# A change to a kernel

A Trainium2 kernel in raw Bass. Each change is traced through the code before it is run; then its result is given, and at the end why.

## The inputs

From the reference program:

~~~python
kernel_name = 'mk_gnn_preln_d4_gnn_r8_937a58'
~~~

The reference program's inputs, by name, type and shape:

~~~text
x: float32 [6250, 128]
src: int32 [100000]
dst: int32 [100000]
edge_attr_3: float32 [100000, 3]
edge_attr_50: float32 [100000, 50]
edge_attr_64: float32 [100000, 64]
edge_weight: float32 [100000]
L0_gnn_W_lin: float32 [128, 128]
L0_gnn_b_lin: float32 [128]
L0_gnn_W_att: float32 [256, 4]
L0_gnn_b_att: float32 [4]
L1_gnn_Wdesc: float32 [128, 64]
L1_gnn_Wi: float32 [128, 128]
L1_gnn_bi: float32 [128]
L1_gnn_Wj: float32 [128, 128]
L1_gnn_bj: float32 [128]
L1_gnn_Wri1: float32 [3, 128, 128]
L1_gnn_bri1: float32 [3, 128]
L1_gnn_Wri2: float32 [3, 128, 128]
L1_gnn_bri2: float32 [3, 128]
L1_gnn_Wd: float32 [128, 128]
L1_gnn_bd: float32 [128]
L1_gnn_u: float32 [128]
L1_gnn_Wra1: float32 [2, 128, 128]
L1_gnn_bra1: float32 [2, 128]
L1_gnn_Wra2: float32 [2, 128, 128]
L1_gnn_bra2: float32 [2, 128]
L2_gnn_msg_w: float32 [256, 128]
L2_gnn_msg_b: float32 [128]
L2_gnn_msg_g: float32 [128]
L2_gnn_msg_beta: float32 [128]
L2_gnn_upd_w: float32 [256, 128]
L2_gnn_upd_b: float32 [128]
L2_gnn_upd_g: float32 [128]
L2_gnn_upd_beta: float32 [128]
L2_gnn_gate_w: float32 [128, 1]
L2_gnn_gate_b: float32 [1]
L3_gnn_mlp_w1: float32 [128, 50]
L3_gnn_mlp_b1: float32 [128]
L3_gnn_mlp_w2: float32 [128, 128]
L3_gnn_mlp_b2: float32 [128]
L3_gnn_lin1_w: float32 [128, 128]
L3_gnn_lin2_w: float32 [128, 128]
L3_gnn_lin2_b: float32 [128]
~~~

## The kernel

This version passes the check below. Parts that the changes do not touch are left out, as marked.

~~~python
from contextlib import ExitStack
import concourse.bass as bass
from concourse import mybir
ALU = mybir.AluOpType
ACT = mybir.ActivationFunctionType
F32 = mybir.dt.float32
BF16 = mybir.dt.bfloat16
F16 = mybir.dt.float16
I32 = mybir.dt.int32
AX = mybir.AxisListType.X
P = 128
N = 6250
# ... lines 13 to 15 left out
GT = 8
T = 784
EP = T * P
PAD_KEY = NP - 1
SLOTS = T + NB - 1
G = 4
STEPS = SLOTS // G
TSTEPS = T // G
KEEP = 16
KEPT0 = 20
H = 128
HEADS = 4
A50, A64, A3 = 50, 64, 3
# ... lines 29 to 32 left out
RING = 8
# ... lines 34 to 36 left out
DROW = 132
AW = H + 1
# ... lines 39 to 42 left out
SEC = 448
NSEC = NP // SEC
WIDE = 2 * SEC
NW = NP // WIDE
# ... lines 47 to 53 left out
BANK = 512
# ... lines 55 to 61 left out
        self.i, self.half, self.par, self.fourth, self.quad, self.ring = i, half, par, fourth, quad, ring
# ... lines 63 to 71 left out
    def wait(self, back=0):
        self.until(self.done - back)
# ... lines 74 to 77 left out
def run_steps(eng, chain, stages, n, unroll=2):
    lag = max(t[1] for t in stages)
    total = max(t[1] + (t[3] if len(t) > 3 else n) for t in stages)
    first = max(lag + 2, 2)
    while unroll and (n - first) % unroll:
        first += 1
    def one(r, k=None):
        for t in stages:
            c, size = r - t[1], (t[2] if len(t) > 2 else 1)
            if c % size or (k is None and not 0 <= c < (t[3] if len(t) > 3 else n)):
                continue
            steps = []
            for i in range(c, c + size):
                if k is None:
                    steps.append(Step(i, i // 2, i % 2, i // 4, i % 4, i % RING, i // RING))
                else:
                    steps.append(Step(unroll * k + i, (unroll // 2) * k + i // 2, i % 2, (unroll // 4) * k + i // 4,
                                      i % 4, i % RING, (unroll // RING) * k + i // RING))
            t[0](steps if size > 1 else steps[0])
    if not unroll or n < first + 2 * unroll:
        for r in range(total):
            one(r)
        return
    for r in range(first):
        one(r)
    rounds = (n - first) // unroll
    for u in range(unroll):
        before = chain.done
        one(first + u)
        chain.per = chain.per + chain.done - before if u else chain.done - before
    first += unroll
    with eng.Fori(0, rounds - 1) as k:
        chain.loop = k
        start = chain.done
        for u in range(unroll):
            one(first + u, k)
        assert chain.done - start == chain.per
    chain.loop = None
    chain.done = start + chain.per * (rounds - 1)
    for r in range(n, total):
        one(r)
def wait_step(eng, sem, st, back=0):
    v = st.i + (1 - back)
    if isinstance(v, int) and v <= 0:
        return
    eng.wait_ge(sem, v)
# ... lines 124 to 141 left out
def dram(kn, name, shape, dt=F32):
    return kn.nc.dram_tensor(name, shape, dt, kind="Internal").ap()
def phase(kn, name, build, psums=(), sbufs=(), sems=(), pairs=()):
    nc = kn.nc
    with ExitStack() as ctx:
        res, used = {}, []
        for n, shape, dt in psums:
            res[n] = ctx.enter_context(nc.psum_tensor(f"{name}_{n}", shape, dt))
        for n, shape, dt in sbufs:
            res[n] = ctx.enter_context(nc.sbuf_tensor(f"{name}_{n}", shape, dt))
        for n in sems:
            res[n] = nc.alloc_semaphore(f"{name}_{n}")
            used.append(res[n])
        for n in pairs:
            res[n] = [nc.alloc_semaphore(f"{name}_{n}{j}") for j in range(2)]
            used += res[n]
        bodies = build(res)
        own = {n: nc.alloc_semaphore(f"{name}_{n}_own") for n in bodies}
        used += list(own.values())
        with nc.Block() as block:
            for eng_name, body in bodies.items():
                def run(eng, body=body, sem=own[eng_name]):
                    body(eng, Chain(eng, sem))
                {"sync": block.sync, "tensor": block.tensor, "vector": block.vector,
                 "scalar": block.scalar, "gpsimd": block.gpsimd}[eng_name](run)
        nc.clear_and_free_semaphores(used)
        nc.all_engine_barrier()
def setup(kn, ctx):
    nc = kn.nc
    def sb(name, shape, dt=F32):
        return ctx.enter_context(nc.sbuf_tensor(name, shape, dt))
    kn.X = sb("x_nodes", [P, NB, H])
    kn.ident = sb("ident", [P, P])
    kn.identb = sb("identb", [P, P], BF16)
    kn.ones = sb("ones", [P, P])
    kn.iota = sb("iota", [P, P])
    kn.iotab = sb("iotab", [P, P], BF16)
    kn.pcol = sb("pcol", [P, 1])
    kn.zero1 = sb("zero1", [P, 1])
    kn.half1 = sb("half1", [P, 1])
    kn.cap1 = sb("cap1", [P, 1])
    kn.eps1 = sb("eps1", [P, 1])
    kn.hp1 = sb("half_pi", [P, 1])
    kn.softcols = sb("softcols", [P, 2])
    kn.start = sb("start", [P, 2, NB])
    kn.count = sb("count", [P, 2, NB])
    kn.slot_reg = sb("slot_reg", [P, SLOTS], I32)
    kn.kept_reg = sb("kept_reg", [P, SLOTS], I32)
    kn.cols = sb("columns", [P, 4, SLOTS])
    kn.local = kn.cols[:, :, :].rearrange("p (q c) s -> p q c s", c=2)[:, :, 1, :]
    kn.wt = kn.cols[:, 0, :]
    kn.src_of = kn.cols[:, 2, :].bitcast(I32)
    kn.W = sb("k_weights", [P, len(MATS), H])
    kn.V = sb("k_vectors", [P, len(VECS)])
    kn.R = sb("k_rows", [P, len(ROWS), H])
    kn.tab0 = sb("table", [P, NB * TW])
    kn.TB = kn.tab0[:, 0:NB * H].rearrange("p (b h) -> p b h", h=H)
    kn.sjt = sb("sj_parts", [P, 3, HEADS, NB], BF16)
    kn.node_ld = nc.alloc_semaphore("node_ld")
    kn.low_st = nc.alloc_semaphore("low_st")
    kn.cut = sb("k_cut", [P, SLOTS])
    kn.first = kn.cut[:, 0:8 * NB].rearrange("p (b k) -> p b k", k=8)
    kn.first_at = sb("first_at", [P, NB], I32)
def node_buffers(kn, ctx):
    def sb(name, shape, dt=F32):
        return ctx.enter_context(kn.nc.sbuf_tensor(name, shape, dt))
    kn.dst_of = sb("k_dst_of", [P, T], I32)
    kn.both = sb("both", [P, 2 * NB * AW])
    kn.sums0 = kn.both[:, 0:NB * AW]
    kn.Hn = kn.sums0[:, 0:NB * H].rearrange("p (b h) -> p b h", h=H)
    kn.odd = kn.both[:, NB * AW:]
    kn.AC = kn.odd[:, 0:NB * H].rearrange("p (b h) -> p b h", h=H)
    kn.gate = sb("gate", [P, NB])
def flat(kn, t):
    return t[:, :, :].rearrange("p b h -> p (b h)")
def constants(kn):
    def sb(name, shape, dt):
        return kn.keys_ctx.enter_context(kn.nc.sbuf_tensor(name, shape, dt))
    ins = kn.ins
    kn.lo_rows = dram(kn, "lo_rows", (2, EP), F16)
    kn.before = sb("before", [P, P], F32)
    kn.beforeh, kn.penh, kn.identh, kn.onesh, kn.iotah = (
        sb(n, [P, P], F16) for n in ("beforeh", "penh", "identh", "onesh", "iotah"))
    kn.twiceh = sb("twiceh", [P, P], F16)
    kn.tile_counts = sb("tile_counts", [P, GT * NB], F32)
    kn.tile_base = sb("tile_base", [P, 2, GT * NB], F16)
    kn.kin = sb("kin", [P, 2, T], I32)
    kn.klh = sb("klh", [P, 2, T], F16)
    kn.khh = sb("khh", [P, 2, T], F16)
    kn.klf = sb("klf", [P, T], F32)
    kn.linb = sb("linb", [P, 2, T], F16)
    def build(r):
# ... lines 234 to 269 left out
        def sync(e, ch):
# ... lines 271 to 279 left out
            e.dma_start(kn.R[:, :, :].rearrange("p r h -> p (r h)"),
                        ins["rows"].to_broadcast([P, len(ROWS) * H])).then_inc(kn.node_ld, 16)
# ... lines 282 to 285 left out
    phase(kn, "const", build, sbufs=[("ii", [P, P], I32), ("ip", [P, 1], I32), ("lin", [P, 2, T], I32),
                                     ("a", [P, 2, T], I32), ("b", [P, 2, T], I32), ("c", [P, 2, T], I32)],
          sems=["ready", "pad", "ld", "lo"])
# ... lines 289 to 296 left out
def front(kn):
# ... lines 298 to 301 left out
    kn.firsts = dram(kn, "firsts", (EP, 8))
    def build(r):
        def vector(e, ch):
# ... lines 305 to 310 left out
            def center():
                rows = (mat(kn, "msg_top"), mat(kn, "msg_bottom"), row(kn, "msg_b"))
# ... lines 313 to 335 left out
            for i in range(total):
# ... lines 337 to 342 left out
                if i < n:
# ... lines 344 to 346 left out
                    spread_high(kn, e, r["hi"][:, i % 2, :, :, :], r["steps"], i).then_inc(r["hot"], 1)
# ... lines 348 to 376 left out
        def tensor(e, ch):
            for i in range(total):
# ... lines 379 to 399 left out
                if b is not None:
# ... lines 401 to 403 left out
                    e.transpose(r["pA"][:, 0:P], r["hb"][:, b % 2, :], kn.ident[:, :]).then_inc(r["turned"], 1)
                if i < n:
                    e.wait_ge(r["hot"], i + 1)
# ... lines 407 to 411 left out
        def scalar(e, ch):
# ... lines 413 to 415 left out
            for i in range(first, total):
                b = turn_of.get(i - 6)
                if b is not None:
# ... lines 419 to 421 left out
                    e.activation(r["xlT"][:, b % 2, :], r["pC"][:, 0:P], ACT.Copy).then_inc(r["xlT_ok"], 1)
                b = turn_of.get(i - 2)
                if b is not None:
                    e.wait_ge(r["turned"], b + 1)
                    if b > 1:
                        e.wait_ge(r["lin_ok"], b - 1)
                    e.activation(r["hT"][:, b % 2, :], r["pA"][:, 0:P], ACT.Copy).then_inc(r["hT_ok"], 1)
                b = turn_of.get(i)
                if b is not None:
                    if b > 1:
                        e.wait_ge(r["turned"], b - 1)
# ... lines 433 to 441 left out
    phase(kn, "front", build, psums=[(m, [P, BANK], F32) for m in ("hs", "hd", "pA", "pB", "pC", "pD")],
          sbufs=[("los", [P, 2, P, GT], F16), ("hi", [P, 2, 2, NB, GT], F16), ("steps", [P, P, GT], F16),
# ... lines 444 to 447 left out
          sems=["zero_ok", "zeroed", "var_ok", "std", "scales", "hot", "pe", "normed", "turned", "hT_ok",
                "lin_ok", "xl_ok", "xl_turned", "xlT_ok", "att_ok", "s_ok"])
def offsets(kn):
    half = SLOTS // 2
    nt = -(-T // P)
    def build(r):
        def tensor(e, ch):
# ... lines 455 to 460 left out
            e.matmul(r["small"][:, 3 * NB:4 * NB], kn.ones[:, :], r["group"][:, :], start=True, stop=True,
                     skip_group_check=True).then_inc(r["sums"], 1)
# ... lines 463 to 471 left out
        def vector(e, ch):
# ... lines 473 to 478 left out
            e.wait_ge(r["sums"], 1)
# ... lines 480 to 516 left out
            rows = r["row"][:, :, :].rearrange("p t b -> p (t b)")
# ... lines 518 to 535 left out
    phase(kn, "offsets", build, psums=[("small", [P, 512], F32), ("tiles", [P, 2, 2, 512], F32)],
               sbufs=[("is", [P, SLOTS], I32), ("s", [P, SLOTS], F32), ("last", [P, nt], F32), ("tot", [P, 2 * NB], F32),
# ... lines 538 to 541 left out
               sems=["grouped", "sums", "iota", "less", "counted"])
def sort(kn):
# ... lines 544 to 546 left out
    kn.by_src_rec = dram(kn, "src_records", (EP, P))
    def bank(st, u):
        return ((1, 2, 0, 2) if st.par else (0, 1, 2, 0))[u]
    def build(r):
        def sync(e, ch):
            def load_rows(st):
                wait_step(e, r["turned"], st, 2)
# ... lines 554 to 564 left out
        def vector(e, ch):
# ... lines 566 to 575 left out
            def hot(st):
                wait_step(e, r["placed"], st, 4)
                both_hot(kn, e, r["ohhi"][:, st.quad, :, :, :], st.i).then_inc(r["hot"], 1)
                wait_load(e, r["ld"], st, 2)
                rows = r["rows"][:, st.par, :, :]
                ch(e.tensor_scalar(r["ohTs"][:, st.quad, :], rows[:, 1, :], kn.pcol[:, 0:1], None, ALU.is_equal))
                e.tensor_scalar(r["ohTd"][:, st.quad, :], rows[:, 0, :], kn.pcol[:, 0:1], None, ALU.is_equal
                                ).then_inc(r["turned"], 1)
            def score(st, u):
                e.wait_ge(r["looked"], st.i * 4 + (u + 1))
                e.tensor_tensor(r["prod"][:, 2 * u:2 * u + 2, :, :],
                                r["sj"][:, bank(st, u), 0:2 * wide].rearrange("p (t k b) -> p t k b", t=2, k=HEADS),
                                r["ohhi"][:, st.quad, 0, 2 * u:2 * u + 2, :].unsqueeze(2).to_broadcast([P, 2, HEADS, NB]),
                                ALU.mult).then_inc(r["scored"], 1)
# ... lines 590 to 616 left out
        def scalar(e, ch):
# ... lines 618 to 626 left out
            def wide_hot(st):
                wait_step(e, r["turned"], st)
                wait_step(e, r["ranked"], st, 2)
                e.activation(r["ohTf"][:, st.par, :], r["ohTs"][:, st.quad, :], ACT.Copy).then_inc(r["widened"], 1)
# ... lines 631 to 635 left out
            def keys(st):
                wait_quad(e, r, "rec_ld", st, 1)
                e.activation(r["rec"][:, st.quad, :, W_DST:W_SRC + 1].rearrange("p t q -> p q t"),
                             kn.kin[:, :, bass.ds(st.i * GT, GT)], ACT.Copy).then_inc(r["keyed"], 1)
            run_steps(e, ch, [(wide_hot, 1), (low, 0), (keys, 2), (mask, 1)], n, 0)
            ch.wait()
        def tensor(e, ch):
            def prefix(st):
                wait_step(e, r["hot"], st)
                wait_step(e, r["low"], st)
                if not isinstance(st.i, int) or st.i:
# ... lines 647 to 653 left out
            def same(st):
                wait_step(e, r["turned"], st)
# ... lines 656 to 663 left out
            def rank(st):
# ... lines 665 to 668 left out
                for j in range(GT):
                    out, at = r["rank"][:, j * NB:(j + 1) * NB], slice(j * P, (j + 1) * P)
# ... lines 671 to 675 left out
            def drank(st):
                wait_step(e, r["hot"], st)
# ... lines 678 to 685 left out
            def look(st, u):
                v = st.i * 4 + (((-2, -1, 0, 2) if st.par else (-1, -1, 0, 1))[u])
                if not isinstance(v, int) or v > 0:
                    e.wait_ge(r["scored"], v)
                for i in range(2):
                    t = r["ohTd"][:, st.quad, (2 * u + i) * P:(2 * u + i + 1) * P]
                    for part in range(3):
                        ins = e.matmul(r["sj"][:, bank(st, u), i * wide:(i + 1) * wide], t,
# ... lines 694 to 702 left out
            run_steps(e, ch, [(prefix, 1), (same, 1), (late, 3), (rank, 2), (drank, 2), (early, 2)], n, 0)
        def gpsimd(e, ch):
# ... lines 705 to 709 left out
                    e.indirect_dma_start(kn.by_src_rec[:, :],
                                         bass.IndirectOffsetOnAxis(ap=r["idx"][:, st.quad, j:j + 1], axis=0),
                                         r["rec"][:, st.quad, j, :], None).then_inc(r[f"sent{st.quad}"], 16)
            run_steps(e, ch, [(send, 0)], n, 0)
            for j in range(4):
                e.wait_ge(r[f"sent{j}"], 16 * GT * (-(-(n - j) // 4)))
        return dict(sync=sync, vector=vector, scalar=scalar, tensor=tensor, gpsimd=gpsimd)
    phase(kn, "sort", build, psums=[("same", [P, 2, 4, P], F32), ("prefix", [P, BANK], F32),
                                    ("rank", [P, BANK], F32), ("drank", [P, BANK], F32),
                                    ("sj", [P, 3, BANK], F32)],
               sbufs=[("rows", [P, 2, 2, GT * P], F16), ("rec", [P, 4, GT, P], F32), ("ohlo", [P, 2, GT, P], F16),
                      ("ohhi", [P, 4, 2, GT, NB], F16), ("ohTs", [P, 4, GT * P], F16), ("ohTd", [P, 4, GT * P], BF16),
                      ("ohTf", [P, 2, GT * P], F32), ("dist", [P, GT, P], F16), ("mask", [P, 2, GT, P], F16), ("pick", [P, 2, GT, NB], F32),
                      ("prod", [P, GT, HEADS, NB], F32), ("idx", [P, 4, GT], I32), ("pos", [P, 2, GT], F32), ("upto", [P, 4, GT, NB], F32)],
               sems=["cleared", "bumped", "hot", "low", "widened", "turned", "prefixed", "same_done", "masked", "ranked", "dranked",
                     "taken", "dtaken", "looked", "scored", "placed", "keyed"]
                    + [f"{m}{j}" for m in ("rec_ld", "sent") for j in range(4)],
               pairs=["ld"])
def mat(kn, name, rows=P):
    return kn.W[0:rows, MATS.index(name), :]
def vec(kn, name):
    i = VECS.index(name)
    return kn.V[:, i:i + 1]
def row(kn, name):
    return kn.R[:, ROWS.index(name), :]
def block(kn, t, b):
    return flat(kn, t)[:, bass.ds(b * P, P)]
# ... lines 737 to 743 stand in the diff
            if j == 0:
                blocks[:] = slot_values(kn, e, kn.slot_regs["vector"], st, 64 * q + 32)
                wait_step(e, r["summed"], st)
                wait_step(e, r["added"], st, 1)
# ... lines 748 to 754 stand in the diff
            else:
                ins.then_inc(r["added"], 1)
        return add
    return [(stage(j), lag, 1, STEPS) for j in range(G)]
def hot_stages(kn, e, ch, r, q, lag, back, ring, scale=None):
    def stage(j):
        def hot(st):
            if j == 0:
                wait_step(e, r["summed"], st, back)
            at = bass.ds(st.i * G + j, 1)
            out = r["oh"][:, st.quad if ring == 4 else st.par, j, :]
            if scale is None:
                ins = e.tensor_scalar(out, kn.iota[:, :], kn.local[:, q, at], None, ALU.is_equal)
            else:
                ins = e.tensor_scalar(out, kn.iota[:, :], kn.local[:, q, at], scale[:, at], ALU.is_equal, ALU.mult)
            if j < G - 1:
                ch(ins)
            else:
                ins.then_inc(r["hot"], 1)
        return hot
    return [(stage(j), lag, 1, STEPS) for j in range(G)]
def in_turn(a, b):
    return [t for pair in zip(a, b) for t in pair]
def l0_segments(kn):
    kn.run_ml = dram(kn, "run_ml", (EP, 2 * HEADS))
    fl = flat(kn, kn.AC)
    firsts = fl.rearrange("p (c k) -> p c k", k=8)
# ... lines 782 to 786 left out
    both = hl.rearrange("p (c k) -> p c k", k=2 * HEADS)
    def build(r):
# ... lines 789 to 833 left out
            ch(e.tensor_scalar(r["through"][:, :], r["any"][:, :].to_broadcast([P, HEADS]), -1.0, 1.0, ALU.mult, ALU.add))
# ... lines 835 to 891 left out
    phase(kn, "l0g", build, psums=[(n, [P, BANK], F32) for n in ("pa", "pb", "pc")],
               sbufs=[("cont", [P, T], F32), ("mask", [P, T], F32),
# ... lines 894 to 896 left out
               sems=["first_sent", "ld", "st", "both_ok", "ends_ok", "rows_ok", "carried", "back", "diffs", "exps"])
def l0_messages(kn):
    kn.by_dst = dram(kn, "dst_rows", (EP + SPARE * P, DROW))
# ... lines 900 to 905 left out
    def build(r):
        def sync(e, ch):
            rows = kn.by_src_rec.rearrange("(t p) c -> p t c", p=P)
# ... lines 909 to 915 left out
        def vector(e, ch):
            ch(e.tensor_tensor(r["f"][:, :], kn.start[:, 1, :], kn.count[:, 1, :], ALU.add))
            ch.wait()
            e.tensor_scalar(r["at"][:, :], r["f"][:, :], -1.0, 0.0, ALU.add, ALU.max).then_inc(r["at_ok"], 1)
# ... lines 920 to 978 left out
            def local_b(st):
                ch.until(at["local"])
                wait_step(e, r["turned"], st, 4)
                for j in range(G):
                    ins = e.tensor_scalar(r["oh"][:, st.quad, j, :], kn.iotab[:, :],
                                          kn.local[:, 1, bass.ds(st.i * G + j, 1)], None, ALU.is_equal)
                    if j < G - 1:
                        ch(ins)
                ins.then_inc(r["hot"], 1)
# ... lines 988 to 993 left out
            e.wait_ge(r["msg_ok"], STEPS)
# ... lines 995 to 999 left out
        def tensor(e, ch):
            def turn(st):
                wait_step(e, r["hot"], st)
# ... lines 1003 to 1005 left out
                ins.then_inc(r["turned"], 1)
# ... lines 1007 to 1017 left out
        def scalar(e, ch):
# ... lines 1019 to 1021 left out
            def rows(st):
                wait_step(e, r["picked"], st)
                wait_step(e, r["msg_ok"], st, 4)
                e.activation(r["hs"][:, st.quad, :, :], r["pX"][:, st.par, :, 0:TW], ACT.Copy).then_inc(r["rows_ok"], 1)
            def copy(st):
                wait_step(e, r["turned"], st)
                wait_step(e, r["picked"], st, 4)
                e.activation(r["ohT"][:, st.quad, :, :], r["pT"][:, st.par, 0:G, :], ACT.Copy).then_inc(r["ohT_ok"], 1)
# ... lines 1030 to 1037 left out
        def gpsimd(e, ch):
# ... lines 1039 to 1052 left out
            for j in range(4):
                e.wait_ge(r[f"sent{j}"], 16 * G * (STEPS // 4))
        return dict(sync=sync, vector=vector, tensor=tensor, scalar=scalar, gpsimd=gpsimd)
    phase(kn, "l0d", build, psums=[("pT", [P, 2, 2 * G, P], BF16), ("pX", [P, 2, G, 2 * P], F32)],
               sbufs=[("oh", [P, 4, G, P], BF16), ("ohT", [P, 4, G, P], F32),
# ... lines 1058 to 1061 left out
               sems=["at_ok", "got", "table_ok", "spare", "hot", "turned", "ohT_ok", "picked", "rows_ok", "a_ok", "exp_ok", "msg_ok",
                     "loaded", "meta_ok"] + [f"ld{c}" for c in range(8)] + [f"sent{j}" for j in range(4)])
def l0_sums(kn):
    by_tile = kn.by_dst[0:EP, :].rearrange("(t p) c -> p t c", p=P)
    def sums(r, st, j):
        return r["pR"][:, st.par, j // 2, (j % 2) * 256:(j % 2) * 256 + AW]
    def kept(kn, e, name, st):
# ... lines 1069 to 1073 left out
    def build(r):
        def sync(e, ch):
            def load(st):
                wait_step(e, r["summed"], st, 8)
                wait_step(e, r["taken"], st, 8)
                e.dma_start(r["rows"][:, bass.ds((st.i % KEPT0) * (G * DROW), G * DROW)].rearrange("p (t c) -> p t c", c=DROW),
                            by_tile[:, bass.ds(st.i * G, G), :]).then_inc(r[f"ld{st.ring}"], 16)
            run_steps(e, ch, [(load, 0)], TSTEPS, RING)
        def gpsimd(e, ch):
            def take(st):
                at = kept(kn, e, "gpsimd", st)
                if not isinstance(st.i, int) or st.i < TSTEPS:
                    e.wait_ge(r[f"ld{st.ring}"], st.eighth * 16 + 16)
                for j in range(G):
                    out = kn.cols[:, 0:3, bass.ds(st.i * G + j, 1)].rearrange("p c s -> p (c s)")
                    ins = e.tensor_tensor(out, r["rows"][:, bass.ds(at[j] * DROW + AW, 3)], out, ALU.subtract)
# ... lines 1090 to 1093 left out
            e.wait_ge(r["taken"], STEPS)
            ch(e.tensor_copy(kn.src_of, kn.cols[:, 2, :]))
            ch.wait()
        def vector(e, ch):
            blocks, at = [], {}
            def hot(st):
                wait_step(e, r["taken"], st)
                wait_step(e, r["summed"], st, 2)
                for j in (0, 3)[:1 + st.par]:
                    ins = e.tensor_scalar(r["oh"][:, st.par, j, :], kn.iota[:, :], place(st, j), None, ALU.is_equal)
                    if j < 3 * st.par:
                        ch(ins)
                ins.then_inc(r["hot"], 1)
            def accumulate(e, st, j):
                acc = (kn.odd if j % 2 else kn.sums0)[:, bass.ds(blocks[j] * AW, AW)]
                return e.tensor_tensor(acc, acc, sums(r, st, j), ALU.add)
            def add(st):
                regs = kn.add_regs[st.par]
                blocks[:] = [e.snap(g, min_val=0, max_val=NB - 1) for g in regs]
                wait_step(e, r["summed"], st)
                ch.until(at.get("last", 0))
                wait_step(e, r["added"], st, 1)
# ... lines 1116 to 1120 left out
            def add_rest(st):
# ... lines 1122 to 1125 left out
                accumulate(e, st, 3).then_inc(r["added"], 1)
# ... lines 1127 to 1129 left out
            e.wait_ge(r["added"], STEPS)
        def scalar(e, ch):
            def hot(st):
                wait_step(e, r["taken"], st)
                wait_step(e, r["summed"], st, 2)
# ... lines 1135 to 1142 left out
        def tensor(e, ch):
            def add(st):
                at = kept(kn, e, "tensor", st)
                wait_step(e, r["hot"], st)
                wait_step(e, r["hot_rest"], st)
                wait_step(e, r["added"], st, 2)
# ... lines 1149 to 1151 left out
                ins.then_inc(r["summed"], 1)
            run_steps(e, ch, [(add, 3, 1, STEPS)], TSTEPS, RING)
        return dict(sync=sync, gpsimd=gpsimd, vector=vector, scalar=scalar, tensor=tensor)
    phase(kn, "l0m", build, psums=[("pR", [P, 2, 2, BANK], F32)],
               sbufs=[("rows", [P, KEPT0 * G * DROW], F32), ("oh", [P, 2, G, P], F32)],
               sems=["taken", "hot", "hot_rest", "summed", "added"] + [f"ld{j}" for j in range(RING)])
def gather_rows(kn, e, r, table, width, columns, used, ring=4, steps=STEPS):
    for i in range(steps):
        if i >= ring:
            e.wait_ge(used, i - ring + 1)
        take_waits(e, kn.tally)
        for j in range(G):
            e.indirect_dma_start(r["rows"][:, i % ring, j, 0:width], None, table[:, :],
                                 bass.IndirectOffsetOnAxis(ap=columns[:, i * G + j:i * G + j + 1], axis=0)
                                 ).then_inc(r[f"got{i % ring}"], 16)
# ... lines 1167 to 1169 left out
        self.out, self.w, self.src, self.into, self.plus, self.scale = out, w, src, into, plus, scale
# ... lines 1171 to 1173 left out
def soft_layers(kn, name, layers, columns=()):
    n = NW * len(layers)
    products = [i for i in range(n) if layers[i // NW].w]
# ... lines 1177 to 1181 left out
    def build(r):
        def bank(i):
# ... lines 1184 to 1193 left out
        def tensor(e, ch):
            e.wait_ge(r["made"], 1)
            for i in products:
                lay, m = layers[i // NW], products.index(i)
                if i >= NW and layers[i // NW - 1].out is lay.src:
                    e.wait_ge(r["maxed"], upto(softs, i - NW))
                if m > 3:
                    k = products[m - 4]
                    if layers[k // NW].into is None:
# ... lines 1203 to 1212 left out
                for h in range(2):
                    ins = e.matmul(r["p"][:, m % 4, h, 0:SEC], mat(kn, lay.w), src[:, h, :], start=True, stop=True)
                ins.then_inc(r["product"], 1)
        def vector(e, ch):
            for k, (a, op, b) in enumerate(columns):
                if isinstance(b, str):
# ... lines 1219 to 1223 left out
            for i in range(n + 2):
                lay, c = layers[min(i, n - 1) // NW], i % NW
                if i < n and lay.into is not None:
                    e.wait_ge(r["product"], upto(products, i))
                    state = wide(kn, lay.into, c)
                    if lay.w == "turn":
                        for h in range(2):
                            b = GROUPS * c + 4 * h
                            part_state = lay.into[:, b:b + 4 - h, :]
                            ins = e.tensor_tensor(part_state, part_state, r["p"][:, products.index(i) % 4, h, 0:P * (4 - h)].rearrange(
                                "p (j c) -> p j c", c=P), ALU.add)
                    elif lay.scale:
                        ins = e.scalar_tensor_tensor(state, state, vec(kn, lay.scale), bank(i), ALU.mult, ALU.add)
                    else:
                        ins = e.scalar_tensor_tensor(state, bank(i), column(lay.plus), state, ALU.add, ALU.add)
                    ins.then_inc(r["updated"], 1)
                elif i < n:
                    if lay.w:
                        e.wait_ge(r["product"], upto(products, i))
# ... lines 1243 to 1255 left out
        def scalar(e, ch):
# ... lines 1257 to 1259 left out
            for i in range(len(softs) + 1):
                lay = layers[min(i, n - 1) // NW]
                if i < len(softs) and lay.into is not None:
# ... lines 1263 to 1272 left out
                if i < len(softs):
                    if lay.into is not None:
# ... lines 1275 to 1278 left out
                        ch(e.activation(part(i), part(i), ACT.Exp))
                    done[i] = ch.done
        return dict(tensor=tensor, vector=vector, scalar=scalar)
    phase(kn, name, build, psums=[("p", [P, 4, 2, BANK], F32)],
          sbufs=[("part", [P, 4, 2, SEC], F32), ("cols", [P, max(1, len(columns))], F32)],
          sems=["made", "product", "updated", "clamped", "logged", "maxed"])
def load_records(kn, e, r, column, width, used):
    rows = kn.by_src_rec.rearrange("(t p) c -> p t c", p=P)
    def load(st):
        wait_step(e, used, st, 4)
        e.dma_start(r["rec"][:, st.quad, :, 0:width], rows[:, bass.ds(st.i * G, G), column:column + width]
                    ).then_inc(r[f"ld{st.quad}"], 16)
    return load
def kept_tile(r, at):
    return r["prod"][:, bass.ds(at * P, P)]
def kept_step(r, st):
    return r["prod"][:, bass.ds((st.i % KEEP) * (G * P), G * P)]
def kept_values(kn, e, st):
    regs = kn.slot_regs["tensor"]
    e.load(regs, kn.kept_reg[64:65, bass.ds(st.i * G, G)])
    return [e.snap(g, min_val=0, max_val=KEEP * G - 1) for g in regs]
def l1_edges(kn):
    def build(r):
        at = [0]
        def piece(n):
            at[0] += n
            return kn.tab0[:, at[0] - n:at[0]]
# ... lines 1306 to 1312 stand in the diff
            gather_rows(kn, e, r, kn.l1_rows, H, kn.dst_of, r["prod_ok"], RING, TSTEPS)
        def tensor(e, ch):
            def turn_rec(st):
                wait_quad(e, r, "ld", st, 1)
# ... lines 1317 to 1333 stand in the diff
            def add(st):
# ... lines 1335 to 1352 stand in the diff
            def prod(st):
                e.wait_ge(r["g_done"], st.i * 2 + 2)
# ... lines 1355 to 1372 stand in the diff
    ln2 = [(f"bri1_{k}", 1.0, -LN2) for k in range(3)] + [(f"bra1_{k}", 1.0, -LN2) for k in range(2)]
    shifted = [("bd", 1.0, -LN2), ("bd", -1.0, CAP), ("bd", 1.0, "bra2_0")]
    lay = [Layer(kn.MT, w="turn", src=kn.MT, into=kn.AC, y=kn.AC)]
    for k in range(3):
        lay.append(Layer(kn.TB, w=f"Wri1_{k}", src=kn.MT, bias=f"bri1_{k}", less=k))
        lay.append(Layer(kn.MT, w=f"Wri2_{k}", src=kn.TB, into=kn.AC, plus=f"bri2_{k}", y=kn.AC))
    lay.append(Layer(kn.TB, w="Wd", src=kn.MT, into=kn.Hn, scale="u", y=kn.Hn, less=5, cap=6))
    lay.append(Layer(kn.MT, w="Wra1_0", src=kn.TB, bias="bra1_0", less=3))
    lay.append(Layer(kn.TB, w="Wra2_0", src=kn.MT, into=kn.Hn, plus=7, y=kn.Hn))
    lay.append(Layer(kn.MT, w="Wra1_1", src=kn.TB, bias="bra1_1", less=4))
    lay.append(Layer(w="Wra2_1", src=kn.MT, into=kn.Hn, plus="bra2_1"))
    soft_layers(kn, "mlp", lay, ln2 + shifted)
def halves(k):
    return (2 * k, 2 * k + 1)
def members(q):
    b = GROUPS * (q // 2) + 4 * (q % 2)
    return range(b, b + 4 - q % 2)
def through(q):
    return members(q)[-1] + 1
def few_blocks(t, q):
    m = members(q)
    return t[:, m[0]:m[-1] + 1, :]
def group(t, k):
    return t[:, GROUPS * k:GROUPS * (k + 1), :]
def four(t, q):
    return t[:, q % 2, 0:P * len(members(q))].rearrange("p (j c) -> p j c", c=P)
def group_stats(e, ch, r, t, k, n, after):
    six, mv = r[f"six{n}"], r[f"mv{n}"]
# ... lines 1401 to 1405 left out
        ins = e.bn_aggr(mv[:, b, :], six[:, 6 * b:6 * b + 6])
# ... lines 1407 to 1409 left out
def group_root(kn, e, r, k, n):
    at = slice(GROUPS * k, GROUPS * (k + 1))
    e.wait_ge(r[f"var{n}"], k + 1)
    e.activation(r[f"std{n}"][:, at], r[f"mv{n}"][:, at, 1], ACT.Sqrt, bias=kn.eps1[:, 0:1]).then_inc(r[f"root{n}"], 1)
def group_scales(e, ch, r, k, n):
    at = slice(GROUPS * k, GROUPS * (k + 1))
# ... lines 1416 to 1432 left out
def l1_nodes(kn):
    kn.dst_local = dram(kn, "dst_local", (SLOTS * P,), BF16)
    kn.l1_rows = dram(kn, "l1_rows", (NP, H))
# ... lines 1436 to 1439 left out
    def build(r):
        a, clip = r["a"], r["clip"][:, :]
        small, at = r["small"], 0
# ... lines 1443 to 1452 left out
        def gpsimd(e, ch):
            e.wait_ge(r["none_ok"], 1)
            for k in range(GROUPS):
                t, acc, o = group(own[:, :, 0:H], k), group(even[:, :, 0:H], k), group(odd[:, :, 0:H], k)
                ch(e.tensor_tensor(t, t, r["none"][:, GROUPS * k:GROUPS * (k + 1)].unsqueeze(2).to_broadcast([P, GROUPS, H]),
                                   ALU.mult))
                ch(e.tensor_tensor(acc, acc, o, ALU.add))
                ch.wait()
                e.tensor_tensor(acc, acc, t, ALU.add).then_inc(r["summed"], 1)
# ... lines 1462 to 1467 left out
            e.wait_ge(r["summed"], GROUPS)
        def tensor(e, ch):
# ... lines 1470 to 1474 left out
            def product_i(k):
# ... lines 1476 to 1478 left out
                for h in range(2):
                    ins = e.matmul(r["pI"][:, k % 2, h, 0:SEC], mat(kn, "Wi"), pick("s", k)[:, h * SEC:(h + 1) * SEC],
                                   start=True, stop=True)
                ins.then_inc(r["prod_i"], 1)
            def turn(k):
                for q in halves(k):
# ... lines 1485 to 1490 left out
                    ins.then_inc(r["turned"], 1)
# ... lines 1492 to 1508 left out
        def vector(e, ch):
# ... lines 1510 to 1523 left out
            def add(k):
                e.wait_ge(r["summed"], k + 1)
                x = group(kn.X, k)
                e.tensor_tensor(x, x, group(even[:, :, 0:H], k), ALU.add).then_inc(r["added"], 1)
# ... lines 1528 to 1566 left out
            for i in range(GROUPS + 4):
                if i < GROUPS:
                    add(i)
                    group_stats(e, ch, r, kn.X, i, 0, lambda: e.wait_ge(r["added"], i + 1))
# ... lines 1571 to 1583 left out
        def scalar(e, ch):
            e.wait_ge(r["row_turned"], 1)
            e.activation(r["lrow"][:, 0:4 * P], r["pJ"][:, 0, :], ACT.Copy).then_inc(r["row_ok"], 1)
            e.activation(r["lrow"][:, 4 * P:6 * P], r["pJ"][:, 1, 0:2 * P], ACT.Copy).then_inc(r["row_ok"], 1)
            e.activation(r["lrow"][0:left, 6 * P:7 * P], r["pJ"][0:left, 1, 2 * P:3 * P], ACT.Copy).then_inc(r["row_ok"], 1)
# ... lines 1589 to 1594 left out
            def copy(k):
                for q in halves(k):
                    e.wait_ge(r["turned"], q + 1)
                    e.activation(few_blocks(kn.Hn, q), four(r["pT"], q), ACT.Copy).then_inc(r["copied"], 1)
# ... lines 1599 to 1639 left out
        def sync(e, ch):
# ... lines 1641 to 1645 left out
            rows = kn.l1_rows.rearrange("(b p) h -> p b h", p=P)
            for k in range(GROUPS):
                e.wait_ge(r["maxed_j"], k + 1)
                e.dma_start(rows[:, GROUPS * k:GROUPS * (k + 1), :], group(kn.TB, k)).then_inc(r["st"], 16)
            e.wait_ge(r["st"], 16 * (GROUPS + 2))
        return dict(gpsimd=gpsimd, tensor=tensor, vector=vector, scalar=scalar, sync=sync)
    phase(kn, "l1n", build, psums=[("pT", [P, 2, BANK], F32), ("pI", [P, 2, 2, BANK], F32), ("pJ", [P, 2, BANK], F32)],
          sbufs=[("lrow", [P, 7 * P], BF16), ("six0", [P, 6 * NB], F32), ("a", [P, 3, SLOTS], F32), ("clip", [P, SLOTS], F32),
                 ("small", [P, 6 * NB + 1], F32)]
          + [(n, [P, 2, WIDE], F32) for n in ("s", "part", "part_i", "part_j")],
          sems=["none_ok", "summed", "clipped", "row_turned", "row_ok", "sq", "rooted", "capped", "cosine", "added", "turned",
                "copied", "capped1", "logged", "maxed", "prod_i", "prod_j", "maxed_i", "maxed_j", "added_j", "clamped_i",
                "clamped_j", "logged_i", "logged_j", "st"] + norm_sems(0))
def l2_nodes(kn):
    kn.l2_rows = dram(kn, "l2_rows", (NP, H))
    w = MATS.index("msg_top")
    w3 = kn.W[:, w:w + 3, :].rearrange("p m h -> p (m h)")
    def build(r):
        def tensor(e, ch):
            def turn_in(q):
                if q > 1:
                    e.wait_ge(r["added"], q - 1)
                for j, b in enumerate(members(q)):
                    ins = e.transpose(four(r["pA"], q)[:, j, :], kn.Hn[:, b, :], kn.ident[:, :])
                ins.then_inc(r["turned"], 1)
# ... lines 1671 to 1677 left out
            def products(q):
                e.wait_ge(r["hT_ok"], q + 1)
                for j, b in enumerate(members(q)):
                    if b > 3:
                        e.wait_ge(r["tab_ok"], b - 3)
                    e.matmul(r["pC"][:, b % 4, 0:3 * P], r["hT"][:, q % 2, j, :], w3, start=True, stop=True
                             ).then_inc(r["prod"], 1)
# ... lines 1685 to 1694 left out
        def vector(e, ch):
            e.memset(kn.AC[:, :, :], 0.0).then_inc(r["cleared"], 1)
            for k in range(GROUPS + 1):
                if k < GROUPS:
                    for q in halves(k):
                        e.wait_ge(r["turned"], q + 1)
                        x = few_blocks(kn.X, q)
                        e.tensor_tensor(x, x, four(r["pA"], q), ALU.add).then_inc(r["added"], 1)
                    group_stats(e, ch, r, kn.X, k, 0, lambda: e.wait_ge(r["added"], 2 * k + 2))
# ... lines 1704 to 1713 left out
                if k:
                    if k > 2:
                        e.wait_ge(r["st"][(k - 1) % 2], 16 * ((k - 1) // 2))
                    for j in range(GROUPS):
                        b = GROUPS * (k - 1) + j
                        e.wait_ge(r["prod"], b + 1)
                        e.tensor_tensor(r["a"][:, (k - 1) % 2, j, :], r["pC"][:, b % 4, 0:P], row(kn, "msg_b"), ALU.add
                                        ).then_inc(r["rowed"], 1)
                        e.tensor_tensor(kn.MT[:, b, :], r["pC"][:, b % 4, 2 * P:3 * P], row(kn, "upd_b"), ALU.add
                                        ).then_inc(r["kept"], 1)
# ... lines 1724 to 1726 left out
            e.wait_ge(r["kept"], NB)
        def scalar(e, ch):
            for k in range(GROUPS + 1):
                if k < GROUPS:
                    group_root(kn, e, r, k, 0)
                if k:
                    for q in halves(k - 1):
                        e.wait_ge(r["out_turned"], q + 1)
                        if q > 1:
                            e.wait_ge(r["prod"], through(q - 2))
# ... lines 1737 to 1740 left out
                if k:
                    for b in range(GROUPS * (k - 1), GROUPS * k):
                        e.wait_ge(r["rowed"], b + 1)
                        e.wait_ge(r["kept"], b + 1)
                        e.activation(kn.TB[:, b, :], r["pC"][:, b % 4, P:2 * P], ACT.Copy).then_inc(r["tab_ok"], 1)
# ... lines 1746 to 1756 left out
    phase(kn, "l2t", build, psums=[("pA", [P, 2, BANK], F32), ("pT", [P, 2, BANK], F32), ("pC", [P, 4, BANK], F32)],
          sbufs=[("a", [P, 2, GROUPS, P], F32), ("hT", [P, 2, 4, P], F32), ("gz", [P, GROUPS, P], F32)] + norm_buffers(0),
          sems=["cleared", "added", "turned", "out_turned", "hT_ok", "prod", "rowed", "kept", "tab_ok", "z_ok"] + norm_sems(0),
          pairs=["st"])
def l2_finish(kn):
    kn.l3_rows = dram(kn, "l3_rows", (NP, H))
    def over(name):
        return row(kn, name).unsqueeze(1).to_broadcast([P, GROUPS, H])
    def build(r):
        def tensor(e, ch):
            for k in range(GROUPS + 3):
                if k < GROUPS:
                    for q in halves(k):
# ... lines 1770 to 1773 left out
                        ins.then_inc(r["turned"], 1)
                    for q in halves(k):
                        e.wait_ge(r["T_ok"], q + 1)
                        if q > 1:
                            e.wait_ge(r["summed"], through(q - 2))
# ... lines 1779 to 1781 left out
                        ins.then_inc(r["prod"], 1)
# ... lines 1783 to 1798 left out
        def vector(e, ch):
# ... lines 1800 to 1808 left out
            for k in range(GROUPS + 2):
                if k < GROUPS:
                    for q in halves(k):
                        e.wait_ge(r["prod"], q + 1)
                        for j, b in enumerate(members(q)):
                            e.scalar_tensor_tensor(kn.MT[:, b, :], four(r["pC"], q)[:, j, :], r["f"][:, b:b + 1],
                                                   kn.MT[:, b, :], ALU.mult, ALU.add).then_inc(r["summed"], 1)
                    group_stats(e, ch, r, kn.MT, k, 0, lambda: e.wait_ge(r["summed"], GROUPS * (k + 1)))
# ... lines 1817 to 1868 left out
    phase(kn, "l3t", build, psums=[(n, [P, 2, BANK], F32) for n in ("pA", "pC", "pT", "pB")],
          sbufs=[("T", [P, 2, 4, P], F32), ("hT", [P, 2, 4, P], F32), ("f", [P, NB], F32), ("valid", [P, NB], F32),
                 ("g", [P, NB], F32)] + norm_buffers(0) + norm_buffers(1),
          sems=["turned", "T_ok", "prod", "summed", "out_turned", "hT_ok", "lin_ok", "tab_ok", "st"]
          + norm_sems(0) + norm_sems(1))
def l2_edges(kn):
    def build(r):
# ... lines 1876 to 1924 left out
        def vector(e, ch):
            def turned(st):
# ... lines 1927 to 1955 left out
    phase(kn, "l2e", build, psums=[("pV", [P, 4, G, P], F32), ("pR", [P, 2, G, P], F32)],
               sbufs=[("rows", [P, 4, G, H], F32), ("lrow", [P, 4, G * P], BF16), ("ohT", [P, 2, G, P], F32),
                      ("oh", [P, 4, G, P], F32), ("z", [P, 4, G, H], F32)],
               sems=["turned", "v_ok", "squared", "std_ok", "scaled", "affine", "z_ok", "hot", "summed", "added"]
               + [f"ld{j}" for j in range(4)] + [f"got{j}" for j in range(4)])
def l3_edges(kn):
    wide = 64
    def build(r):
        r["rows"] = flat(kn, kn.MT)[:, 0:RING * G * H].rearrange("p (k j h) -> p k j h", k=RING, j=G)
        at = [0]
        def piece(n):
            at[0] += n
            return kn.tab0[:, at[0] - n:at[0]]
# ... lines 1969 to 1975 left out
            run_steps(e, ch, [(load_records(kn, e, r, 0, A50, r["rec_turned"]), 0)], TSTEPS, 0)
        def gpsimd(e, ch):
            gather_rows(kn, e, r, kn.l3_rows, H, kn.dst_of, r["prod_ok"], RING, TSTEPS)
        def tensor(e, ch):
            def turn_rec(st):
# ... lines 1981 to 2007 left out
            def add(st):
                kept = kept_values(kn, e, st)
                wait_step(e, r["hot"], st)
                wait_tiles(e, r["prod_ok"], st)
                wait_step(e, r["added"], st, 2)
                for j in range(G):
                    ins = e.matmul(r["pR"][:, st.par, j, :], r["oh"][:, st.par, j, :], kept_tile(r, kept[j]),
                                   start=True, stop=True)
# ... lines 2016 to 2033 left out
        def vector(e, ch):
# ... lines 2035 to 2043 left out
            def prod(st):
# ... lines 2045 to 2057 left out
    phase(kn, "l3e", build, psums=[("pD", [P, 2, BANK], F32), ("pH", [P, 2, BANK], F32), ("pW", [P, 2, G, P], F32),
                                    ("pR", [P, 2, G, P], F32)],
               sbufs=[("prod", [P, KEEP * G * P], F32)],
               sems=["cleared", "hot", "even", "rec_turned", "dT_ok", "h_done", "log_ok", "s_ok",
                     "w_done", "w_ok", "prod_ok", "summed", "added"]
               + [f"ld{j}" for j in range(4)] + [f"got{j}" for j in range(RING)])
def l3_finish(kn):
    whole = N // P
    def build(r):
# ... lines 2067 to 2091 left out
                e.tensor_tensor(x, x, group(kn.Hn, k), ALU.add).then_inc(r["kept"], 1)
# ... lines 2093 to 2111 left out
                e.tensor_tensor(x, x, group(kn.MT, k), ALU.add).then_inc(r["added"], 1)
# ... lines 2113 to 2148 left out
    phase(kn, "l3c", build, psums=[("p", [P, 4, BANK], F32), ("pA", [P, 2, BANK], F32)],
          sbufs=[("part", [P, 2, GROUPS, P], F32), ("T", [P, 4, 4, P], F32)],
          sems=["product", "copied", "biased", "clamped", "logged", "maxed", "turned", "added", "kept", "st"])
# ... lines 2152 to 2194 left out
def build_program(nc, ins, out):
    kn = Buffers()
    kn.nc, kn.ins, kn.out = nc, ins, out
    kn.tally = nc.alloc_semaphore("tally")
    kn.slot_regs = {n: [e.alloc_register(f"slot{j}") for j in range(G)]
                    for n, e in (("vector", nc.vector), ("tensor", nc.tensor), ("scalar", nc.scalar), ("sync", nc.sync),
                                ("gpsimd", nc.gpsimd))}
    kn.add_regs = [[nc.vector.alloc_register(f"add{h}_{j}") for j in range(G)] for h in range(2)]
    with ExitStack() as ctx:
# ... lines 2204 to 2211 left out
        with ExitStack() as square_ctx:
            kn.sq = square_ctx.enter_context(nc.sbuf_tensor("squares", [P, SLOTS, 3], F32))
# ... lines 2214 to 2217 left out
        kn.MT = ctx.enter_context(nc.sbuf_tensor("spare", [P, NB, H], F32))
# ... lines 2219 to 2239 left out
~~~

## The check

Each version is built for the chip and then run in the instruction-level simulator with its race detector on. The run must end, and the outputs must be finite and agree with the reference within bounds. A version can fail by a data race, a semaphore race, a deadlock, NaN or inf, wrong values, a read of memory that it has not written, or a refusal by the build. The simulator fills memory that was never written with NaN and refuses most reads of bytes that still belong to an earlier tile.

## Change 1, to the kernel above

~~~diff
--- before.py
+++ after.py
@@ -737,7 +737,7 @@
 def slot_values(kn, e, regs, st, which, first=0):
     e.load(regs, kn.slot_reg[which:which + 1, bass.ds(st.i * G + first * G, G)])
     return [e.snap(g, min_val=0, max_val=(T if which % 64 == 0 else NB) - 1) for g in regs]
-def add_stages(kn, e, ch, r, q, lag, into):
+def add_stages(kn, e, ch, r, q, lag, into, sums=None):
     blocks, last = [], [0]
     def stage(j):
         def add(st):
@@ -748,7 +748,8 @@
             else:
                 ch.until(last[0])
             acc = block(kn, into, blocks[j])
-            ins = e.tensor_tensor(acc, acc, r["pR"][:, st.par, j, :], ALU.add)
+            bank = sums(st) if sums else r["pR"][:, st.par, :, :]
+            ins = e.tensor_tensor(acc, acc, bank[:, j, :], ALU.add)
             if j < G - 1:
                 ch(ins)
                 last[0] = ch.done
@@ -1306,7 +1307,14 @@
         r["rows"] = piece(RING * G * H).rearrange("p (k j h) -> p k j h", k=RING, j=G)
         r["rec"] = piece(4 * G * A64).rearrange("p (k j c) -> p k j c", k=4, j=G)
         r["oh"] = piece(2 * G * P).rearrange("p (k j c) -> p k j c", k=2, j=G)
-        r["dT"] = piece(4 * P).rearrange("p (k u c) -> p k u c", k=2, u=2)
+        turned = piece(4 * P).rearrange("p (k u c) -> p k u c", k=2, u=2)
+        def across(st):
+            return turned[:, st.i % 3, :, :] if st.i % 3 < 2 else r["dT"][:, :, :]
+        def products(st, q):
+            at = (st.i // 2) % 2 * 2 * P
+            return r["pG"][:, st.par, q, at:at + 2 * P]
+        def sums(st):
+            return r["pR"][:, st.i % 3, :, :]
         def sync(e, ch):
             run_steps(e, ch, [(load_records(kn, e, r, C64, A64, r["rec_turned"]), 0)], TSTEPS, 0)
         def gpsimd(e, ch):
@@ -1317,17 +1325,17 @@
                 wait_step(e, r["dT_ok"], st, 2)
                 take_waits(e, kn.tally)
                 for u in range(2):
-                    ins = e.transpose(r["pD"][:, st.par, u * P:(u + 1) * P],
+                    ins = e.transpose(r["pD"][:, (2 * st.par + u) * P:(2 * st.par + u + 1) * P],
                                       r["rec"][:, st.quad, 2 * u:2 * u + 2, :].rearrange("p q c -> p (q c)"), kn.ident[:, :])
                 ins.then_inc(r["rec_turned"], 1)
             def mults(st):
                 wait_step(e, r["dT_ok"], st)
-                wait_step(e, r["prod_ok"], st, 2)
+                wait_step(e, r["prod_ok"], st, 4)
                 w = mat(kn, "Wdesc")
                 for u in range(2):
                     for q in range(2):
                         at = slice(q * A64, (q + 1) * A64)
-                        ins = e.matmul(r["pG"][:, st.par, q, u * P:(u + 1) * P], r["dT"][at, st.par, u, :], w[at, :],
+                        ins = e.matmul(products(st, q)[:, u * P:(u + 1) * P], across(st)[at, u, :], w[at, :],
                                        start=True, stop=True)
                         if u:
                             ins.then_inc(r["g_done"], 1)
@@ -1335,18 +1343,19 @@
                 kept = kept_values(kn, e, st)
                 wait_step(e, r["hot"], st)
                 wait_tiles(e, r["prod_ok"], st)
-                wait_step(e, r["added"], st, 2)
+                wait_step(e, r["added"], st, 3)
                 for j in range(G):
-                    ins = e.matmul(r["pR"][:, st.par, j, :], r["oh"][:, st.par, j, :], kept_tile(r, kept[j]),
+                    ins = e.matmul(sums(st)[:, j, :], r["oh"][:, st.par, j, :], kept_tile(r, kept[j]),
                                    start=True, stop=True)
                 ins.then_inc(r["summed"], 1)
-            run_steps(e, ch, [(mults, 1), (add, 3, 1, STEPS), (turn_rec, 0)], TSTEPS, 0)
+            run_steps(e, ch, [(add, 6, 1, STEPS), (mults, 3), (turn_rec, 0)], TSTEPS, 0)
         def scalar(e, ch):
             def copy_rec(st):
                 wait_step(e, r["rec_turned"], st)
-                if not isinstance(st.i, int) or st.i > 1:
-                    e.wait_ge(r["g_done"], st.i * 2 - 2)
-                e.activation(r["dT"][:, st.par, :, :].rearrange("p u c -> p (u c)"), r["pD"][:, st.par, 0:2 * P], ACT.Copy
+                if st.i > 2:
+                    e.wait_ge(r["g_done"], st.i * 2 - 4)
+                e.activation(across(st).rearrange("p u c -> p (u c)"),
+                             r["pD"][:, 2 * st.par * P:2 * (st.par + 1) * P], ACT.Copy
                              ).then_inc(r["dT_ok"], 1)
             run_steps(e, ch, [(copy_rec, 0)], TSTEPS, 0)
         def vector(e, ch):
@@ -1355,18 +1364,18 @@
                 e.wait_ge(r[f"got{st.ring}"], st.eighth * (16 * G) + 16 * G)
                 wait_step(e, r["summed"], st, 4)
                 e.tensor_tensor(kept_step(r, st).rearrange("p (u q c) -> p q u c", u=2, q=2),
-                                r["pG"][:, st.par, :, 0:2 * P].rearrange("p q (u c) -> p q u c", u=2),
+                                r["pG"][:, st.par, :, (st.i // 2) % 2 * 2 * P:((st.i // 2) % 2 + 1) * 2 * P].rearrange("p q (u c) -> p q u c", u=2),
                                 r["rows"][:, st.ring, :, :].rearrange("p (u q) c -> p q u c", q=2), ALU.mult
                                 ).then_inc(r["prod_ok"], 1)
             ch(e.memset(kn.MT[:, :, :], 0.0))
             ch.wait()
-            run_steps(e, ch, in_turn(add_stages(kn, e, ch, r, 1, 6, kn.MT), hot_stages(kn, e, ch, r, 1, 4, 2, 2))
-                      + [(prod, 4)], TSTEPS, 0)
+            run_steps(e, ch, in_turn(add_stages(kn, e, ch, r, 1, 11, kn.MT, sums), hot_stages(kn, e, ch, r, 1, 8, 2, 2))
+                      + [(prod, 6)], TSTEPS, 0)
             e.wait_ge(r["added"], STEPS)
         return dict(sync=sync, tensor=tensor, scalar=scalar, vector=vector, gpsimd=gpsimd)
-    phase(kn, "l1e", build, psums=[("pD", [P, 2, BANK], F32), ("pG", [P, 2, 2, BANK], F32),
-                                    ("pR", [P, 2, G, P], F32)],
-               sbufs=[("prod", [P, KEEP * G * P], F32)],
+    phase(kn, "l1e", build, psums=[("pD", [P, BANK], F32), ("pG", [P, 2, 2, BANK], F32),
+                                    ("pR", [P, 3, G, P], F32)],
+               sbufs=[("prod", [P, KEEP * G * P], F32), ("dT", [P, 2, P], F32)],
                sems=["hot", "rec_turned", "dT_ok", "g_done", "prod_ok", "summed", "added"]
                + [f"ld{j}" for j in range(4)] + [f"got{j}" for j in range(RING)])
 def l1_layers(kn):
~~~

### Trace

1. Hunks in order.
 - `add_stages`: new argument `sums`. The PSUM operand of the add is `sums(st)[:, j, :]` when `sums` is given, else `pR[:, st.par, j, :]`.
 - `l1_edges` setup: `turned` (4*P columns of `tab0`) plus a new SBUF `dT` [P, 2, P] form a ring of three through `across`. `products` picks half a bank of `pG`, and `sums` picks `pR[st.i % 3]`.
 - `turn_rec`: writes `pD` at columns `2*par*P` upward, with `pD` now one bank.
 - `mults`: `prod_ok` back 4 instead of 2, with new source and destination.
 - `add` (tensor): `added` back 3, `pR` ring of 3. Stage lags are add 6, mults 3, turn_rec 0.
 - `copy_rec`: waits `g_done >= 2i-4` from i = 3, reads half of `pD`, writes `across(st)`.
 - `prod`: reads half `(i//2) % 2` of the `pG` banks. Vector lags are add 11, hot 8, prod 6.
 - `phase`: `pD` [P, BANK], `pR` [P, 3, G, P], SBUF `dT` added.

2. PSUM space. `pD` takes 512 fp32, 1 bank. `pG` takes 2*2 = 4 banks. `pR` takes 3*4*128 fp32, 3 banks. The total is 8 banks, and the Trainium skill's PSUM page gives 8 per partition. It fits. The SBUF growth is 2*128*4 = 1024 bytes per partition; the whole total cannot be formed because definitions such as `TW` are left out.

3. Forms. Every `run_steps` call in this phase has unroll 0, so `st.i` is a Python int, and `st.i % 3`, `(st.i // 2) % 2` and `if st.i > 2` are legal. `across(st)[at, u, :]` with `at` 0:64 or 64:128 is [64, 128], matching `w[at, :]`. The product view is columns 0:256 or 256:512, inside one bank. `prod` reads the same columns: i = 0 and 1 use 0:256, i = 2 and 3 use 256:512. Every fp32 output is 128 columns wide and stays in one bank.

4. Does the `dT` ring lose data? Slots are i = 0 `turned[0]`, 1 `turned[1]`, 2 `dT`, 3 `turned[0]`. `copy_rec(3)` waits `g_done >= 2`. `mults` increments `g_done` for u = 1 and each q, two per step, so 2 means mults(0) has ended. At i = 100 the wait is 196, which is mults(97), the previous user of slot 1. `mults(st)` waits `dT_ok` for its own copy, so `dT` is written before it is read. Closed.

5. Does the `pR` ring hold? Sum s writes slot s % 3 after `added >= s-2`, so add(s-3) is done. The vector add reads slot s % 3 after `summed >= s+1`. The `oh` ring of two is guarded by `summed` back 2 in `hot_stages`. Closed.

6. Can the new lags deadlock? Vector round R runs add(R-11) and hot(R-8), then prod(R-6). Tensor round r runs add(r-6), mults(r-3), turn_rec(r).
 - Tensor add(s), round s+6, needs hot(s) in vector round s+8. Ahead of it stands prod(s+1), which needs mults(s+1) from tensor round s+4 and sum(s-3). Both are earlier.
 - That vector round's add(s-3) needs sum(s-3), from tensor round s+3. hot(s) needs sum(s-2), from round s+4.
 - turn_rec(t) needs copy(t-2), which needs mults(t-5), round t-2.
 - mults(m), round m+3, needs prod(m-4), vector round m+2, whose preceding hot(m-6) and add(m-9) are satisfied by earlier sums.
 - Rows gather i waits for prod(i-8). The tail runs sums to STEPS and adds to STEPS+11 rounds.
 No cycle appears. The body of `wait_tiles` is left out, but a slot step needs tiles no later than its own step, and prod(s) precedes hot(s).

7. `pG` halves: can TensorE write a bank that VectorE is reading? mults(m) and prod(m-2) use the same banks, in different halves. The direct wait is `prod_ok >= m-3`, so it covers only prod(m-4). An indirect order exists for m >= 3: tensor add(m-3) precedes mults(m) in the same round and waits for hot(m-3). That hot is in vector round m+5, behind prod(m-2) in round m+4. For m = 50, hot(47) is in round 55 and prod(48) in round 54. So the steady state is ordered through that chain if vector completion follows its queue. For m = 2 no add precedes it. mults(2) has no `prod_ok` wait, while prod(0) needs only `g_done >= 2` and its rows. mults(2) writes columns 256:512 of `pG[:, 0, q]` and prod(0) reads 0:256 of the same banks, with nothing between them. That pair is unordered.

8. `pD`: can TensorE write while ScalarE reads? `turn_rec(st)` has `wait_step(e, r["dT_ok"], st, 2)`, which is `dT_ok >= st.i - 1`, so copy_rec(st-2) has ended. copy_rec(st-1) is released by `rec_turned >= st` alone (plus an older `g_done`).
 - Trip 1: turn_rec(0) writes columns 0:256. turn_rec(1) has value 0, so it waits for no copy, and writes 256:512 of the same 2 KiB bank. copy_rec(0) starts at `rec_turned >= 1` and reads 0:256.
 - Trip 100: turn_rec(100) needs `dT_ok >= 99`, copies 0 to 98. copy_rec(99) reads 256:512 while turn_rec(100) writes 0:256.
 - Trip 195 has the same shape.

9. Does another wait cover it? Tensor round 100 has add(94) and mults(97) before turn_rec(100). mults(97) waits `dT_ok >= 98`, weaker than 99. add(94) waits for hot(94), vector round 102, behind prod(95), which depends on mults(95), its rows and sum(91). `added`, `summed` and `prod_ok` derive from earlier steps too, and none depends on copy 99. `ld` concerns loads. Nothing orders turn_rec(st) against copy_rec(st-1).

10. Are disjoint bytes enough? The Trainium skill's PSUM page says no: TensorE writing and ScalarE reading one bank in the same 32-partition quadrant at once raises a collision, even at disjoint columns, and guards must go by bank. Both accesses use all 128 partitions. Before the change `pD[:, st.par, ...]` put the two steps in different banks, so the back-2 wait was sufficient. The kernel elsewhere orders even reads by bank: in `l2_nodes` the scalar engine waits `rowed` and `kept` before reading `pC[:, b % 4, P:2 * P]`, whose columns the vector reads do not touch.

11. Weighing. Values, rings and progress close. The fault met first is the `pD` bank shared by turn_rec(1) and copy_rec(0), repeated at each step. The `pG` pair mults(2) and prod(0) is second and happens once. The missing order is certain; actual overlap in time depends on engine timing, which leaves some chance of passing if only coinciding accesses are reported. The forecast is a PSUM bank conflict reported as a race.

Verdict before the run: it fails with a data race (chance of passing: 30 in 100).

### Result

The version failed with a data race.

~~~text
PsumBankConflict: PSUM bank conflict (core 0): Activation READ(l1e_pD) and the earlier PE WRITE(l1e_pD) both use PSUM bank 0, partitions 0-31, and nothing orders them: the earlier instruction is PE instruction #9715 and engine Activation is only synchronized with PE instructions through #9714.
Prior Instruction I-54258 :  PE Matmult out=[dt.float32@l1e_pD_set+256:[[512, 128], [1, 128]]] in=[dt.float32@ident_set:[[128, 128], [1, 128]], dt.float32@table_set+4352:[[6909, 128], [1, 128]]] start_tensor_calc=True stop_tensor_calc=True is_transpose=True tile_size=(128, 128) tile_position=(0, 0) 
Current Instruction I-64722 : ACT Activation wait:S[l1e_rec_turned]>=1 out=[dt.float32@table_set+6144:[[6909, 128], [1, 256]]] in=[dt.float32@l1e_pD_set:[[512, 128], [1, 256]], 0, 1, 0] func=ActivationFunctionType.Copy  update:S[l1e_dT_ok]++1
~~~

## Trying a fix

Step 8 found this: PE #9715 is `turn_rec(1)` writing `l1e_pD` from +256, while the Activation, `copy_rec(0)`, synchronized through #9714, reads the same bank. `turn_rec` must wait for the preceding copy. Step 7's `mults(2)` and `prod(0)` pair needs its bank-wide back 2 again.

~~~diff
--- before.py
+++ after.py
@@ -1323,5 +1323,5 @@
             def turn_rec(st):
                 wait_quad(e, r, "ld", st, 1)
-                wait_step(e, r["dT_ok"], st, 2)
+                wait_step(e, r["dT_ok"], st, 1)
                 take_waits(e, kn.tally)
                 for u in range(2):
@@ -1331,5 +1331,5 @@
             def mults(st):
                 wait_step(e, r["dT_ok"], st)
-                wait_step(e, r["prod_ok"], st, 4)
+                wait_step(e, r["prod_ok"], st, 2)
                 w = mat(kn, "Wdesc")
                 for u in range(2):
~~~

`turn_rec(t)` now waits for `copy_rec(t-1)`, which needs only `turn_rec(t-1)` and `mults(t-4)`, both in tensor round t-1. `mults(m)` waits for `prod(m-2)`, whose tensor needs, `mults(m-2)` and sum m-6, come by round m. Neither wait closes a cycle, and both shared banks become ordered. PSUM stays at 8 banks. The remaining risk is a fault in the left-out waits, hidden by the first stop. Chance of passing: 88 in 100.

The patched version passed the check.

The run confirms that the two waits together give an ordered, live program; it tests neither alone and was not made on a chip. The patch cures the fault. It gives up the overlap of `turn_rec(st)` with `copy_rec(st-1)`. The back-2 wait on `prod_ok` adds an order only at `mults(2)`: from m = 3 on, the chain in step 7, through tensor `add(m-3)` and `hot(m-3)`, already put `prod(m-2)` before `mults(m)`. With that order at every step, the `pG` halves allow no overlap of the two. The forecast's "`mults(m-2)` and sum m-6, come by round m" is false: `mults(m-2)` is in round m+1, still before `mults(m)` in round m+3.

## Why change 1 failed

The deciding rule is the Trainium skill's PSUM page, guard by bank and quadrant, whatever columns are used; the check asks for an order between the two accesses. Before the change the two parities of `pD` lay in different banks, so the back-2 wait covered each bank's previous reader. By that page a chip would be harmed whenever the two overlap in time: a PSUM_COLLISION error and mostly wrong data for the colliding reader.

The trace in hindsight. The verdict was right. Steps 8 to 10 decided it and hold, and the result settles the doubt left in step 11: the check reports a pair that "nothing orders". Step 7's second fault was not reported, since the run stopped on `pD`. The patched version orders that pair too, but no run shows whether the check would have reported it. Step 6 rested partly on the left-out body of `wait_tiles`; the patched version ran to its end with the same lags.

To carry over. When a change packs two ring slots of a PSUM buffer that two engines share into one bank, recheck every wait by bank and quadrant and not by columns: a back-2 wait that suited two banks leaves the neighbouring step's write unordered with the read.
